# A change to a kernel

A Trainium2 kernel in raw Bass for eight cores. Each change is traced through the code before it is run; then its result is given, and at the end why.

## The inputs

The reference program's inputs, by name, type and shape, before any split over the cores:

~~~text
L0_attn_u: float32 [8, 512, 128]
L0_attn_W_in: float32 [772, 128]
L0_attn_conv_w: float32 [512, 1, 4]
L0_attn_conv_b: float32 [512]
L0_attn_W_rxbc: float32 [512, 256]
L0_attn_W_rdt: float32 [4, 256]
L0_attn_dt_bias: float32 [4]
L0_attn_A_log: float32 [4]
L0_attn_D_param: float32 [4]
L0_attn_norm_w: float32 [256]
L0_attn_W_out: float32 [128, 256]
L0_ffn_centroids: float32 [8, 128]
L0_ffn_ln_g: float32 [8, 128]
L0_ffn_ln_b: float32 [8, 128]
L0_ffn_w1: float32 [8, 512, 128]
L0_ffn_b1: float32 [8, 512]
L0_ffn_w2: float32 [8, 128, 512]
L0_ffn_b2: float32 [8, 128]
L1_attn_Wq: float32 [128, 128]
L1_attn_Wk: float32 [128, 128]
L1_attn_Wv: float32 [128, 128]
L1_ffn_cn_w1: float32 [128, 128]
L1_ffn_cn_b1: float32 [128]
L1_ffn_cn_w2: float32 [128, 64]
L1_ffn_cn_b2: float32 [64]
L1_ffn_cn_w3: float32 [64, 32]
L1_ffn_cn_b3: float32 [32]
L1_ffn_cn_w4: float32 [32, 1]
L1_ffn_cn_b4: float32 [1]
L1_ffn_gc_w1: float32 [128, 64]
L1_ffn_gc_b1: float32 [64]
L1_ffn_gc_w2: float32 [64, 32]
L1_ffn_gc_b2: float32 [32]
L1_ffn_gc_w3: float32 [32, 1]
L1_ffn_gc_b3: float32 [1]
L1_ffn_adaptive_range: float32 [1]
L2_attn_W_kqv: float32 [384, 128]
L2_ffn_gate_w: float32 [16, 128]
L2_ffn_w_gate: float32 [16, 128, 64]
L2_ffn_w_up: float32 [16, 128, 64]
L2_ffn_w_down: float32 [16, 64, 128]
L2_ffn_sw_gate: float32 [128, 64]
L2_ffn_sw_up: float32 [128, 64]
L2_ffn_sw_down: float32 [64, 128]
L3_attn_q_w: float32 [128, 128]
L3_attn_q_b: float32 [128]
L3_attn_k_w: float32 [128, 128]
L3_attn_k_b: float32 [128]
L3_attn_v_w: float32 [128, 128]
L3_attn_v_b: float32 [128]
L3_attn_out_w: float32 [128, 128]
L3_attn_out_b: float32 [128]
L3_attn_rel_embed: float32 [40, 16]
L3_attn_gru_const: float32 [1, 16, 1, 1]
L3_attn_gru_w: float32 [8, 8]
L3_attn_gru_b: float32 [8]
L3_ffn_W_exp: float32 [128, 512]
L3_ffn_b_exp: float32 [512]
L3_ffn_up_weights: float32 [9, 256, 2, 2]
L3_ffn_up_bias: float32 [512]
L3_ffn_down_weights: float32 [9, 256, 2, 2]
L3_ffn_W_con: float32 [512, 128]
L3_ffn_b_con: float32 [128]
L3_ffn_down_bias: float32 [128]
~~~

## The kernel

This version passes the check below. Parts that the changes do not touch are left out, as marked.

~~~python
from contextlib import ExitStack, contextmanager
import numpy as np
import concourse.bass as bass
from concourse import mybir
F32 = mybir.dt.float32
ACT = mybir.ActivationFunctionType
ALU = mybir.AluOpType
AX = mybir.AxisListType
P = 128
CORES = 8
NT = 512
TOK = NT
CK = TOK // P
# ... lines 14 to 23 left out
def signals(nc, *names):
    with ExitStack() as ctx:
        own = {n: ctx.enter_context(nc.semaphore(n)) for n in names}
# ... lines 27 to 34 left out
HALVES = [slice(h * TOK // 2, (h + 1) * TOK // 2) for h in range(2)]
HALF = TOK // 2
NORM = ("x_out", "n_centred", "n_squared", "n_var", "n_ln", "n_rstd", "n_out")
def norm_on_tensor(pe, s, mem, x, banks, outs_per_half):
    ps = mem["ps"]
# ... lines 40 to 46 left out
def norm_on_scalar(act, s, mem, banks):
    ps, sq, rs = mem["ps"], mem["n_sq"], mem["n_rs"]
# ... lines 49 to 51 left out
    for h, cols in enumerate(HALVES):
# ... lines 53 to 55 left out
        act.activation(rs[:, cols], rs[:, cols], ACT.Exp, scale=-0.5).then_inc(s["n_rstd"], 1)
def norm_on_vector(dve, s, mem, dst, banks):
    for h, cols in enumerate(HALVES):
        dve.wait_ge(s["n_rstd"], h + 1)
        dve.tensor_tensor(dst[:, cols], mem["ps"][banks[h]][:, 0:HALF], mem["n_rs"][:, cols], ALU.mult).then_inc(s["n_out"], 1)
NE = 8
FT = 4
NHM = 4
# ... lines 64 to 71 left out
W_PARTS = 3
# ... lines 73 to 76 left out
def layer0(nc, mem, A, x1, xn, f, pb, bias_dram, prepared, later):
    with ExitStack() as ctx:
        def sb(name, shape, dt=F32):
            return ctx.enter_context(nc.sbuf_tensor("l0_" + name, shape, dt))
# ... lines 81 to 83 left out
        m = dict(
            w_r=sb("w_r", [P, W_PARTS, 2, 4 * P], BF16), w_rdt=sb("w_rdt", [P, 2, W_PARTS, NHM], BF16), Yb=sb("Yb", [P, 2, 1 + TOK], BF16), dtb=sb("dtb", [P, CK * NHM]), a_neg=sb("a_neg", [P, CK * NHM]),
# ... lines 86 to 88 left out
            GM=sb("GM", [P, CK, NHM, P]), lda_upto=sb("lda_upto", [P, CK, NHM, P]), dtx=sb("dtx", [P, CK, DI]), dtxe=sb("dtxe", [P, CK - 1, DI]),
            S=sb("S", [P, CK - 1, DI]), E=sb("E", [P, 2, TOK]), t1=sb("t1", [P, 2, TOK]), g=sb("g", [P, 2, TOK]), rs=sb("rs", [P, TOK]),
# ... lines 91 to 94 left out
        mix = mixture_memory(sb, pb[:, :, :].rearrange("p h c -> p (h c)"), mem, A, xn, gff)
        mix["coef_dram"] = nc.dram_tensor("moe_coef", (NE, TOK), F32, kind="Internal").ap()
        routed = prepared
        if True:
            with ExitStack() as setup:
                def own_sb(name, shape, dt=F32):
                    return setup.enter_context(nc.sbuf_tensor("l0_" + name, shape, dt))
# ... lines 102 to 106 left out
                w_raw = mix["cbc"][:, 0:2, :]
                wdt_raw = own_sb("wdt_raw", [P, 2, NHM])
                prepare = prepare_memory(lambda name, shape: setup.enter_context(nc.sbuf_tensor("l3_" + name, shape, F32)), m)
                setup_stage(nc, mem, A, x0, m, start, mix, f, prepare, bias_dram, prepared, w_in, w_dt, raw, conv_w, conv_b, vec, w_out, w_raw, wdt_raw)
            out = dict(worst=worst, flag=flag, w_out=w_out, x0=x0, x1=x1, xn=xn, gate=gff, scaled=mix["sq"])
            recurrence(nc, mem, [start] * START_SWEEPS + [m] * SWEEPS, out, mix, prepared["experts_loaded"], routed, later)
# ... lines 113 to 122 left out
def halved(t):
# ... lines 124 to 126 left out
    return half.rearrange(f"p ({' '.join(dims)}) -> p {' '.join(dims)}", **dict(zip(dims[:-1], t.shape[1:-1])))
def starting_weights(pool, m, start):
# ... lines 129 to 136 stand in the diff
    k, side = g // 2, g % 2
    return [(FT3 * g + b, k, side, b, k if side == UP else INNER - 1 - k) for b in range(FT3)]
def block_of(k, side, b):
    return FT3 * (2 * k + side) + b
def across(dve, s, done, step, coef, stage_coef, far, src, dst, width):
    for b in range(FT3):
        dve.tensor_scalar(dst[:, b, 0:width], src[:, b, 0:width], coef(0, stage_coef, b), None, ALU.mult).then_inc(s["scaled_across"], 1)
    for b in range(FT3):
        dve.wait_ge(s["scaled_across"], FT3 * step + b + 1)
        dve.scalar_tensor_tensor(dst[:, b, 0:width], src[:, b ^ far, 0:width], coef(1, stage_coef, b), dst[:, b, 0:width], ALU.mult, ALU.add).then_inc(s[done], 1)
def setup_stage(nc, mem, A, x0, m, start, w, f, memory, bias_dram, signal, w_in, w_dt, raw, conv_w, conv_b, vec, w_out, w_raw, wdt_raw):
    ps = mem["ps"]
    pin, zs, xn = m["pin"], m["zs"], w["xn"]
    aff, affx, ea, key, rank, coef_e = (w[n] for n in ("aff", "affx", "ea", "key", "rank", "coef"))
    up, down, tmp, swap, mats, coef, rel_embed, onehot, rows = (memory[k] for k in ("up", "down", "tmp", "swap", "mats", "coef", "rel_embed", "onehot", "rows"))
# ... lines 152 to 193 stand in the diff
            sp.dma_start(mem["centre"][:, :], A["centre"]).then_inc(s["centre_loaded"], 16)
            sp.dma_start(coef[:, :, :, :, :], A["l3_coef"]).then_inc(s["down_loaded"], 16)
            sp.dma_start(down[:, :, :], A["l3_down"]).then_inc(s["down_loaded"], 16)
            sp.dma_start(swap[:, :, :], A["swap"]).then_inc(s["swap_loaded"], 16)
            sp.dma_start(up[:, :, :], A["l3_up"]).then_inc(s["up_loaded"], 16)
            for dst, src in w["loads"][:MIX_FIRST]:
                sp.dma_start(dst, src).then_inc(signal["moe_loaded"], 16)
            for dst, src in ((w_in[:, :, :], A["w_in"]), (conv_w[:, :, :], A["conv_w"]), (conv_b[:, :], A["conv_b"])):
                sp.dma_start(dst, src).then_inc(s["in_loaded"], 16)
            sp.dma_start(mem["ident"][:, :], A["ident"]).then_inc(s["ident_loaded"], 16)
            for dst, src in ((vec[:, :], A["vec"]), (w_raw, A["w_r"]), (wdt_raw[:, :, :], A["w_rdt"]), (w_out[:, :, :], A["w_out"]), (w_dt[:, :], A["w_dt"]),
                             (m["dtb"][:, :], A["dt_bias"]), (m["a_neg"][:, :], A["A_log"]), (m["upto"][:, :], A["upto"]), (m["after"][:, :], A["after"])):
# ... lines 206 to 218 stand in the diff
            sp.dma_start(bias_dram, rows[:, :]).then_inc(signal["bias_stored"], 16)
            sp.wait_ge(signal["bias_stored"], 16)
        LOADED = 16 * 9
        @block.gpsimd
        def _(pool):
# ... lines 224 to 227 left out
            for r in raw:
                pool.memset(r[:, 0:3], 0.0).then_inc(s["raw_zero"], 1)
# ... lines 230 to 237 stand in the diff
                pool.wait_ge(s["wdt"], 2 * part + 1)
                pool.tensor_copy(m["w_rdt"][:, :, part, :], wdt_raw[:, :, :]).then_inc(s["wdt"], 1)
# ... lines 240 to 251 stand in the diff
                if k >= 3:
                    pe.wait_ge(s["newest"], k - 2)
                pe.matmul(ps[IN_BANK[k]][:, :], w_in[:, k, :], xn[:, :], start=True, stop=True).then_inc(s["projected"], 1)
            def bias_row(c):
# ... lines 256 to 258 left out
                else:
                    pe.wait_ge(s["row_done"], c)
                pe.matmul(ps[ROW_BANK][0:NH, :], rel_embed[:, :], onehot[:, c * 512:(c + 1) * 512], start=True, stop=True).then_inc(s["row_mm"], 1)
# ... lines 262 to 264 left out
            norm_on_tensor(pe, s, mem, x0, NORM_BANKS, 0)
            pe.wait_ge(s["up_loaded"], 16)
# ... lines 267 to 303 stand in the diff
            last.then_inc(s["dt_mm"], 1)
            mix(pe, 7)
            bias_row(1)
            for g in range(8, GROUPS_OF_BLOCKS):
                mix(pe, g)
        @block.scalar
        def _(act):
            def projected(k):
                act.wait_ge(s["projected"], k + 1)
                act.activation(raw[k][:, 3:], ps[IN_BANK[k]][:, :], ACT.Copy).then_inc(s["moved_in"], 1)
                act.activation(pin[:, k, :], ps[IN_BANK[k]][:, :], ACT.Identity, scale=conv_w[:, k, 3:4], bias=conv_b[:, k:k + 1]).then_inc(s["newest"], 1)
            def row_moved(c):
                act.wait_ge(s["row_mm"], c + 1)
                act.activation(rows[:, c * 512:(c + 1) * 512], ps[ROW_BANK][0:NH, :], ACT.Copy).then_inc(s["row_done"], 1)
            act.preload_act_table_set("natural_log_exp_and_others")
            act.wait_ge(s["set"], 2)
# ... lines 320 to 327 stand in the diff
            act.activation(ea[:, :, :], aff[:, :, :], ACT.Exp, scale=-1.0).then_inc(s["ea_done"], 1)
# ... lines 329 to 335 stand in the diff
            act.activation(w["rstd"], w["rstd"], ACT.Exp, scale=-0.5).then_inc(s["ln_rs"], 1)
            act.wait_ge(s["pick_mm"], 1)
# ... lines 338 to 359 stand in the diff
                act.activation(zs[:, j, :], ps[IN_BANK[4 + j]][:, :], ACT.Silu).then_inc(s["z_done"], 1)
            act.preload_act_table_set("natural_log_exp_and_others")
        @block.vector
        def _(dve):
# ... lines 364 to 374 left out
            def down_coef(which, st, b):
                return coef[:, DOWN, OWN if which == 0 else INTO, st, b:b + 1]
            dve.wait_ge(s["down_loaded"], 32)
            across(dve, s, "across", 0, down_coef, NST - 1, 1 << (NST - 1 - INNER), down, tmp, P)
            dve.wait_ge(s["across"], FT3)
# ... lines 380 to 384 left out
            dve.tensor_tensor(w["xh"], xn[:, :], ps[MEAN_BANK][:, :], ALU.subtract).then_inc(s["ln_c"], 1)
            dve.wait_ge(s["aff_mm"], 1)
            dve.tensor_copy(aff[:, :, :], ps[SMALL_BANK][:, 0:CK * NE].rearrange("p (t e) -> p t e", t=CK)).then_inc(s["a1"], 1)
            dve.wait_ge(s["a1"], 1)
            dve.tensor_reduce(affx[:, :], aff[:, :, :], AX.X, ALU.max).then_inc(s["mx"], 1)
            dve.wait_ge(s["mx"], 1)
            dve.tensor_tensor(key[:, :, :], aff[:, :, :], affx[:, :, None].to_broadcast([P, CK, NE]), ALU.is_equal).then_inc(s["eq"], 1)
            dve.wait_ge(signal["moe_loaded"], 16 * MIX_FIRST)
# ... lines 393 to 397 left out
            dve.tensor_tensor(key[:, :, :], key[:, :, :], affx[:, :, None].to_broadcast([P, CK, NE]), ALU.is_equal).then_inc(s["oh"], 1)
# ... lines 399 to 410 left out
            dve.wait_ge(s["ln_c"], 1)
            dve.wait_ge(s["ln_rs"], 1)
            dve.tensor_tensor(w["xh"], w["xh"], w["rstd"], ALU.mult).then_inc(s["xh_done"], 1)
# ... lines 414 to 416 left out
            for h in range(2):
                dve.tensor_scalar(w_raw[:, h, :], w_raw[:, h, :], vec[:, 2 + h:3 + h], None, ALU.mult).then_inc(s["scaled"], 1)
# ... lines 419 to 430 left out
def hidden_input(act, w, e):
    t = w["h"][:, e, :] if e < FT else w["tmp"][e % 2]
    return act.activation(t, w["xh"], ACT.Identity, scale=w["ln_g"][:, e:e + 1], bias=w["ln_b"][:, e:e + 1])
def mixture_memory(sb, lent, mem, A, xn, gff):
    w = dict(xn=xn, gff=gff)
    at = 0
    for name, shape in (("w1", (NE, FT * P)), ("w2", (NE, FT, P)), ("cbc", (NE, TOK)), ("h", (FT, TOK))):
# ... lines 438 to 441 left out
    w.update(
        xe=sb("xe", [P, NE, TOK]), xh=mem["ln_xc"][:, :, :].rearrange("p k t -> p (k t)"),
        sq=mem["ln_sq"][:, :, :].rearrange("p k t -> p (k t)"), rstd=mem["ln_rs"][:, :, :].rearrange("p k t -> p (k t)"),
        cent=sb("cent", [P, NE]), ln_g=sb("ln_g", [P, NE]), ln_b=sb("ln_b", [P, NE]), b1=sb("b1", [NE, FT * P]), b2=sb("b2", [P, NE]),
        rank=sb("rank", [P, CK, NE]), aff=sb("aff", [P, CK, NE]), affx=sb("affx", [P, CK]), ea=sb("ea", [P, CK, NE]), key=sb("key", [P, CK, NE]),
        coef=sb("coef", [P, CK, NE]), coefT=sb("coefT", [NE, TOK]), pickT=sb("pickT", [NE, TOK]))
    w["tmp"] = (w["sq"], w["rstd"])
    w["loads"] = [(w["cent"][:, :], A["cent"]), (w["rank"][:, :, :], A["rank"]), (w["ln_g"][:, :], A["ln_g"]), (w["ln_b"][:, :], A["ln_b"]),
                  (w["b1"][:, :], A["b1"]), (w["b2"][:, :], A["b2"]), (w["w1"][:, :, :], A["w1"]), (w["w2"][:, :, :, :], A["w2"])]
    return w
MIX_FIRST = 4
# ... lines 453 to 461 stand in the diff
def finished(done):
    return [n for n in range(FT) if UPS * (n + 1) - 1 in done], [e for e in range(NE) if ALL_UPS + FT * (e + 1) - 1 in done]
def weighable(k):
    return range(max(0, units(k, "head").stop - ALL_UPS) // FT) if k in FILL else range(NE)
def newly_weighable(k):
    return weighable(k)[len(weighable(k - 1)) if k else 0:]
PER_SWEEP = dict(dt_mm=1, pre_mm=4, dt_sum=1, dt_pre=1, pre_done=4, dtr_done=1, act_done=4, g_mm=1, bT_mm=1, bT_done=1, xT_mm=1, dt_w_done=4,
                 dt_abs_done=1, dt_exp=1, dt_log=1, dt_done=1, lda_done=1, small_mm=1, small_moved=1, small_done=1, upto_done=4,
                 rep_done=1, d_mm=4, decay_done=4, Gm_done=1, GM_done=4, dtx_done=4, dt_end_done=1, dtxe_done=3, e_mm=2, E_done=2, st_mm=3, s_mul=2,
# ... lines 471 to 477 stand in the diff
    ps = mem["ps"]
    LAST = len(sweeps) - 1
    from_zero = w is not None
    def is_low(k):
        return "low" in sweeps[k]
# ... lines 483 to 501 left out
    def per_head(a, c):
        return a[:, c * NHM:(c + 1) * NHM][:, :, None].to_broadcast([P, NHM, HF])
# ... lines 504 to 507 left out
    with stage(nc, *PER_SWEEP, *(MIXED if w else ()), *(ENDING if out else ())) as (block, s):
        def need(engine, name, k, i):
            engine.wait_ge(s[name], count(name, k, i))
        if w is not None:
# ... lines 512 to 518 stand in the diff
        @block.tensor
        def _(pe):
            def unit(n):
                if n < ALL_UPS:
                    f, e = n // UPS, n % UPS
                    bank = ps[UP_BANKS[f % 2]]
# ... lines 525 to 531 stand in the diff
                else:
                    e, f = (n - ALL_UPS) // FT, (n - ALL_UPS) % FT
                    if f == 0 and e >= 2:
                        pe.wait_ge(s["weighted"], e - 1)
                    pe.wait_ge(s["h_done"], FT if e or f == FT - 1 else max(f + 1, FT - 1 + e % 2))
                    last = pe.matmul(ps[UP_BANKS[e % 2]][:, :], w["w2"][:, e, f, :], w["h"][:, f, :], start=(f == 0), stop=(f == FT - 1))
                    if f == FT - 1:
                        last.then_inc(s["down_mm"], 1)
            def fill(k, place):
                if w is not None:
                    for n in units(k, place):
                        unit(n)
            def sweep(k, m):
                w_r, w_rdt, Yb, av, lda, lda_upto, bT, dtx, dtxe, S, GM = (m[n] for n in (
                    "w_r", "w_rdt", "Yb", "act", "lda", "lda_upto", "bT", "dtx", "dtxe", "S", "GM"))
                fed = k or not from_zero
# ... lines 548 to 552 left out
                def feed_back(q):
                    if k:
                        need(pe, "fed_back", k - 1, q + 1)
                    for n, p in enumerate(PRE):
                        for h in range(2):
                            for part in range(parts):
                                last = pe.matmul(ps[n][:, HALVES[q]], w_r[:, part, h, p * P:(p + 1) * P], Yb[:, h, HALVES[q]],
                                                 start=(h == 0 and part == 0), stop=(h == 1 and part == parts - 1), skip_group_check=True)
                        if q:
# ... lines 562 to 567 stand in the diff
                        for h in range(2):
# ... lines 569 to 571 left out
                if w is not None and k == 0:
                    pe.wait_ge(loaded, 16 * (len(w["loads"]) - MIX_FIRST))
                fill(k, "head")
                need(pe, "lda_done", k, 1)
                pe.matmul(small_bank[:, 0:HN], m["after"][:, :], lda[:, :], start=True, stop=True)
                pe.matmul(small_bank[:, HN:2 * HN], m["ones"][:, :], lda[:, :], start=True, stop=True).then_inc(s["small_mm"], 1)
                def log_decays(c):
                    need(pe, "upto_done", k, c + 1)
                    if c >= 2:
                        need(pe, "decay_done", k, c - 1)
                    elif fed:
# ... lines 583 to 590 stand in the diff
                    last = turn(ps[4][:, chunk(c)], av[:, B_T, chunk(c)])
                last.then_inc(s["bT_mm"], 1)
                need(pe, "act_done", k, 2)
# ... lines 594 to 599 stand in the diff
                    need(pe, "act_done", k, 3 + j)
# ... lines 601 to 606 stand in the diff
                def chunk_state(c):
# ... lines 608 to 639 left out
                def mean_square(q):
                    need(pe, "sq_done", k, q + 1)
                    need(pe, "s_done", k, q + 2)
                    for j in range(2):
                        last = pe.matmul(ps[4 + q][:, 0:HALF], m["ones"][:, :], m["t1"][:, j, HALVES[q]], start=(j == 0), stop=(j == 1))
                    last.then_inc(s["ms_mm"], 1)
                own_chunks(0)
                past_chunks(0)
# ... lines 648 to 656 stand in the diff
            if True:
                g = sweeps[LAST]["g"]
# ... lines 659 to 664 left out
                pe.transpose(ps[1][0:1, 0:P], out["worst"][:, :], mem["ident"][:, :]).then_inc(s["worst_mm"], 1)
# ... lines 666 to 674 stand in the diff
                cols = HALVES[j]
                pool.tensor_tensor(sweeps[k]["Y"][:, :, cols], sweeps[k]["Y"][:, :, cols], sweeps[k]["Yb"][:, :, 1 + cols.start:1 + cols.stop], ALU.add).then_inc(s["y_kept"], 1)
            def add_expert(e):
                pool.wait_ge(s["weighted"], e + 1)
# ... lines 679 to 685 stand in the diff
                    pool.tensor_tensor(m["lda_upto"][:, c, :, :], m["upto"][:, None, :].to_broadcast([P, NHM, P]),
                                       m["lda"][:, c * NHM:(c + 1) * NHM][:, :, None].to_broadcast([P, NHM, P]), ALU.mult).then_inc(s["upto_done"], 1)
                pool.tensor_copy(m["lda_rep"][:, :, :], m["lda"][:, NHM:][:, :, None].to_broadcast([P, HN - NHM, HF])).then_inc(s["rep_done"], 1)
                if k and not is_low(k - 1):
# ... lines 690 to 704 stand in the diff
                if e < NE - 1:
# ... lines 706 to 709 left out
        def _(act):
            def hidden(f):
                act.wait_ge(s["up_mm"], f + 1)
                act.activation(w["h"][:, f, :], ps[UP_BANKS[f % 2]][:, :], ACT.Relu).then_inc(s["h_done"], 1)
            def filled(k, place):
                if w is not None:
                    for f in finished(units(k, place))[0]:
                        hidden(f)
# ... lines 718 to 723 stand in the diff
                need(act, "dt_w_done", k, 4)
                act.activation(dt_abs[:, :], dt_w[:, :], ACT.Abs).then_inc(s["dt_abs_done"], 1)
                need(act, "dt_abs_done", k, 1)
                act.activation(dt_abs[:, :], dt_abs[:, :], ACT.Exp, scale=-1.0).then_inc(s["dt_exp"], 1)
# ... lines 728 to 730 left out
                filled(k, "head")
                for n, p in enumerate(PRE):
                    if fed:
                        need(act, "pre_done", k, n + 1)
                    act.activation(av[:, p, :], (av if fed and is_low(k) else m["pin"])[:, p, :], ACT.Silu).then_inc(s["act_done"], 1)
# ... lines 736 to 738 left out
                for c in range(CK):
                    if c == 2:
                        need(act, "bT_mm", k, 1)
                        act.activation(m["bT"][:, :, :].rearrange("p c n -> p (c n)"), ps[4][:, 0:BT_COLS], ACT.Copy).then_inc(s["bT_done"], 1)
                    need(act, "d_mm", k, c + 1)
                    act.activation(m["decay"][:, c, :, :].rearrange("p h t -> p (h t)"), ps[D_BANK[c]][:, :], ACT.Exp).then_inc(s["decay_done"], 1)
                filled(k, "cross")
                for q in range(2):
                    need(act, "e_mm", k, q + 1)
                    act.activation(E[:, :, PAST[q]], past(q), ACT.Exp).then_inc(s["E_done"], 1)
# ... lines 749 to 758 stand in the diff
                        act.activation(m["Y"][:, j, :], m["Yb"][:, j, 1:], ACT.Copy).then_inc(s["y_kept"], 1)
                filled(k, "own")
# ... lines 761 to 771 stand in the diff
                if w is not None:
# ... lines 773 to 778 left out
                t1, Yb = sweeps[LAST]["t1"], sweeps[LAST]["Yb"]
                for q, cols in enumerate(HALVES):
                    act.wait_ge(s["diff"], q + 1)
                    act.activation(Yb[:, :, 1 + cols.start:1 + cols.stop], t1[:, :, cols], ACT.Copy).then_inc(s["fed_back"], 1)
        @block.vector
        def _(dve):
            def weigh(e):
                dve.wait_ge(s["down_mm"], e + 1)
                dve.wait_ge(routed["spread"], 16)
                if e >= 2:
                    dve.wait_ge(s["summed"], e - 1)
                dve.scalar_tensor_tensor(w["tmp"][e % 2], ps[UP_BANKS[e % 2]][:, :], w["b2"][:, e:e + 1], w["cbc"][:, e, :],
                                         ALU.add, ALU.mult).then_inc(s["weighted"], 1)
            def sweep(k, m):
                fed = k or not from_zero
# ... lines 794 to 858 left out
                def decay_times_BC(c):
                    need(dve, "decay_done", k, c + 1)
                    dve.tensor_tensor(GM[:, c, :, :], decay[:, c, :, :], Gm[:, c, :][:, None, :].to_broadcast([P, NHM, P]), ALU.mult).then_inc(s["GM_done"], 1)
# ... lines 862 to 879 left out
                def fed_back(q):
                    cols = HALVES[q]
                    after = slice(1 + cols.start, 1 + cols.stop)
                    scale = rs[:, cols][:, None, :].to_broadcast([P, 2, HALF])
                    need(dve, "rs_done", k, q + 1)
                    need(dve, "g_done", k, q + 1)
                    if low:
                        dve.tensor_tensor(m["Yb"][:, :, after], g[:, :, cols], scale, ALU.mult).then_inc(s["fed_back"], 1)
# ... lines 888 to 929 left out
                    dve.tensor_tensor(out["scaled"][:, cols], ps[0][:, cols], out["gate"][:, cols], ALU.mult).then_inc(s["scaled"], 1)
# ... lines 931 to 944 left out
def layout_l0(i, A):
    A["x0"] = i["L0_attn_u"].transpose(0, 2, 1)
    order = [3, 2, 0, 1]
    W = i["L0_attn_W_in"]
# ... lines 949 to 971 left out
def layer1(nc, mem, x, xn, xb, W, f, stacks, all_loaded, bias_loads, lent_load):
    with ExitStack() as ctx:
        def sb(name, shape, dt=F32):
            return ctx.enter_context(nc.sbuf_tensor("l1_" + name, shape, dt))
# ... lines 976 to 984 left out
def attend_and_couple(nc, mem, x, xn, xb, W, f, t, stacks, all_loaded, bias_loads, lent_load):
    ps = mem["ps"]
# ... lines 987 to 999 left out
    with stage(nc, *NORM, "scaled_across", "across", "up_turned", "up_done", "up_read", "gm_done", "half_done", "arc_done", "base_done", "gc_mm", "gc_act", "mm", "acted", "twisted", "fixed_done", "tw_done", "read",
# ... lines 1001 to 1012 left out
        def _(pe):
            def layer(c, l, chunks=range(PIECES)):
                for k in chunks:
# ... lines 1016 to 1022 left out
                    src = xn[:, HALVES[k]] if l == 0 else hid[0:rows[l - 1], k, :]
# ... lines 1024 to 1200 left out
                    dve.tensor_tensor(g[:, k - 1, :], g[:, k - 1, :], ps[tile_bank[k - 1]][:, 0:P], ALU.mult).then_inc(s["scaled"], 1)
# ... lines 1202 to 1244 left out
def cut_part(act, s, t, side, part, copy=ACT.Copy):
# ... lines 1246 to 1253 left out
def parts_in_dram(nc, name):
    return (nc.dram_tensor(name + "_q", (PARTS, HD, NH, NT), mybir.dt.bfloat16, kind="Internal").ap(),
            nc.dram_tensor(name + "_k", (HD, PARTS, NH, NT), mybir.dt.bfloat16, kind="Internal").ap())
# ... lines 1257 to 1290 left out
SCORE_BANKS, TURN_BANKS, OUT_BANK = (0, 1, 2, 6), (3, 4, 7), 5
RING_TILES = 7
NBUF, NTURN, LEAD = len(SCORE_BANKS), len(TURN_BANKS), len(SCORE_BANKS) - 1
# ... lines 1294 to 1312 left out
def copy_out(engine, n, s, mem, t, causal):
# ... lines 1314 to 1318 left out
    src = mem["ps"][TURN_BANKS[n % NTURN]][:, 0:k].rearrange("p (j q) -> p j q", q=P)
    dst = t["PT"][:, m % 2, c, 0:k // P, :]
# ... lines 1321 to 1324 left out
def heads_on_tensor(pe, s, mem, t, stacks, signal, causal, last_bank_free=None):
    ps, vm, PT, sc = mem["ps"], t["vm"], t["PT"], t["sc"]
# ... lines 1327 to 1370 left out
        last = pe.transpose(mem["ps"][3][0:NH, i * P:(i + 1) * P], t["rinv"][:, i, :], mem["ident"][:, :])
# ... lines 1372 to 1434 left out
            dve.tensor_tensor_reduce(sc[:, n % RING_TILES, 0:k], mem["ps"][SCORE_BANKS[n % NBUF]][:, 0:k], b, 1.0, 3e38, ALU.add, ALU.min,
                                     nmax[:, n:n + 1]).then_inc(s["sc_done"], 1)
# ... lines 1437 to 1444 left out
    return dict(sc=sc, gb=gb, f32=sc[:, 0:2, :], vb=sc[:, 2, :].rearrange("p (j e) -> p j e", j=TILES), rb=gb[:, 0, :], rT=gb[0:NH, 1, :],
                parts=sb("parts", [P, 2, PARTS, NT], mybir.dt.bfloat16), vm=sb("vm", [P, GROUPS, TILES, P]), PT=sb("PT", [P, 2, GROUPS, TILES, P]),
                nmax=sb("nmax", [P, NH * TILES]), rsum=sb("rsum", [P, TILES, NH]), rinv=sb("rinv", [P, TILES, NH]))
def layer2(nc, mem, x, xn, xa, W, stacks, lent_loaded):
    ps = mem["ps"]
    NE, TOPK, NPAIR = 16, 8, 8
    with ExitStack() as ctx:
        def sb(name, shape, dt=F32):
            return ctx.enter_context(nc.sbuf_tensor("l2_" + name, shape, dt))
# ... lines 1454 to 1456 left out
        wq, wk, wv, spread, gate_w, wg, wu, wd = (W[k] for k in (
# ... lines 1458 to 1475 left out
        with stage(
# ... lines 1477 to 1499 left out
            def _(pe):
                def up(e):
# ... lines 1502 to 1508 left out
                def down(e):
# ... lines 1510 to 1665 left out
                    dve.tensor_tensor(sq[:, CHUNKS[k]], sq[:, CHUNKS[k]], sat[:, CHUNKS[k]], ALU.mult).then_inc(s["scaled"], 1)
# ... lines 1667 to 1691 left out
FT3 = H3 // P
NST = 9
INNER = 7
# ... lines 1695 to 1698 left out
    return dict(w_up=sb("w_up", [P, H3]), w_down=sb("w_down", [P, FT3, P]), hbias=sb("hbias", [P, FT3]))
def prepare_memory(sb, lent):
# ... lines 1701 to 1705 left out
    up, down, tmp = view("g", FT3, P + 1), view("rs", FT3, P), view("S", FT3, P + 1)
    swap = view("act", INNER, P)
    mats = lent["GM"]
# ... lines 1709 to 1712 left out
    return dict(up=up, down=down, tmp=tmp, swap=swap, mats=mats, coef=coef, rel_embed=rel_embed, onehot=onehot, rows=rows)
# ... lines 1714 to 1721 left out
def layer3(nc, mem, x, xn, W, stacks, f, pb, prepared, out):
    ps = mem["ps"]
    with ExitStack() as ctx:
        def sb(name, shape, dt=F32):
            return ctx.enter_context(nc.sbuf_tensor("l3_" + name, shape, dt))
        sat, fout = sb("sat", [P, TOK]), sb("fout", [P, TOK])
        wq, wk, wv, wo, bvec, gw, gb, gconst, flip, spread = (W[k] for k in (
# ... lines 1729 to 1740 left out
        with stage(
# ... lines 1742 to 1760 left out
            def _(pe):
                def up(i):
# ... lines 1763 to 1874 left out
                    dve.tensor_tensor(sat[:, CHUNKS[k]], sat[:, CHUNKS[k]], fout[:, CHUNKS[k]], ALU.mult).then_inc(s["scaled"], 1)
                    dve.wait_ge(s["scaled"], NCHK + k + 1)
                    dve.tensor_tensor(x[:, CHUNKS[k]], x[:, CHUNKS[k]], sat[:, CHUNKS[k]], ALU.add).then_inc(s["x_out"], 1)
def layout_l3(i, A):
# ... lines 1879 to 1897 left out
    up = np.concatenate([i["L3_ffn_W_exp"].T, i["L3_ffn_b_exp"][:, None]], axis=1)
# ... lines 1899 to 1902 left out
    j, st = np.arange(H3)[None, :], np.arange(NST)[:, None]
    side = (j >> st) & 1
# ... lines 1905 to 1915 left out
def shared_memory(nc, ctx, A):
    def sb(name, shape, dt=F32):
        return ctx.enter_context(nc.sbuf_tensor(name, shape, dt))
    mem = dict(
        ps=[ctx.enter_context(nc.psum_tensor(f"bank{i}", [P, 512], F32)) for i in range(8)],
# ... lines 1921 to 1928 left out
def program(nc, A, out):
    with ExitStack() as ctx:
# ... lines 1931 to 1936 left out
        W = {n: ctx.enter_context(nc.sbuf_tensor("w_" + n, list(A[n].shape), F32)) for n in LATER}
        later = [(W[n][tuple(slice(None) for _ in A[n].shape)], A[n], prepared["weights_loaded"]) for n in LATER if n != LENT]
        f["up_inner"] = W[LENT][:, :, :].rearrange("p a b -> p (a b)")[:, 0:FT3 * (P + 1)].rearrange("p (a b) -> p a b", a=FT3)
        pb = ctx.enter_context(nc.sbuf_tensor("l3_position_bias", [P, NH, PBW], F32))
# ... lines 1941 to 1970 left out
~~~

## The check

Each version is built for the chip and then run in the instruction-level simulator with its race detector on. The run must end, and the outputs must be finite and agree with the reference within bounds. A version can fail by a data race, a semaphore race, a deadlock, NaN or inf, wrong values, a read of memory that it has not written, or a refusal by the build. The simulator fills memory that was never written with NaN and refuses most reads of bytes that still belong to an earlier tile. The race detector takes semaphore waits and drains, with what follows from them, as order. Queue order serves between TensorE's matmuls and transposes, except in the row-tile case below; on another engine it does not order a compute instruction's write after an earlier compute instruction's read, whatever the distance. It also counts as data races, when nothing orders them, two engines on one PSUM bank and 32-partition quadrant, reads included; two matmuls from different row tiles of one tiling mode into one bank and quadrant; and two Pool instructions in which different Q7 cores both read or both write the same 16 partitions, the cores being counted from each operand's start partition. A wait on an engine's compute instruction covers its earlier compute instructions. Most reads of SBUF or PSUM bytes last written under another tensor's name are refused, padding included.

## Change 1, to the kernel above

~~~diff
--- before.py
+++ after.py
@@ -129,8 +129,8 @@
     for k in START_WEIGHTS[1:]:
         whole = tuple(slice(None) for _ in m[k].shape)
         pool.tensor_copy(start[k][whole], m[k][whole])
-ROUTED = ("pick_done", "pick_stored", "pick_spread", "ct_done", "stored", "spread", "t_ready")
-BUTTERFLY_BANKS = (5, 6, 7)
+ROUTED = ("rest", "xe_done", "pick_done", "pick_stored", "pick_spread", "ct_done", "stored", "spread", "t_ready")
+BUTTERFLY_BANKS = ((6, 7), (4, 5))
 OWN, FROM, INTO = 0, 1, 2
 UP, DOWN = 0, 1
 def butterfly_blocks(g):
@@ -152,42 +152,45 @@
     GROUPS_OF_BLOCKS = 2 * INNER
     NORM_BANKS = (0, 1, 2, 3)
     IN_BANK = (0, 1, 2, 0, 1, 2)
-    MEAN_BANK, SMALL_BANK, ROW_BANK = 4, 3, 0
+    MEAN_BANK, SMALL_BANK, ROW_BANK = 3, 3, 0
     def width(side):
         return P + 1 if side == UP else P
     with stage(nc, *NORM, "x_loaded", "centre_loaded", "ident_loaded", "down_loaded", "swap_loaded", "up_loaded", "rows_loaded", "in_loaded", "mixer_loaded", "set",
-               "crossed_up", "crossed_down", "mixed", "moved", "across", "scaled_across", "row_mm", "row_done",
+               "crossed_up", "crossed_down", "crossed_late", "mixed", "moved", "across", "scaled_across", "row_mm", "row_done", "r_parts",
                "raw_zero", "expd", "scaled", "projected", "dt_mm", "moved_in", "newest", "conv", "ln_mm", "ln_c", "ln_sq", "ln_ln", "ln_rs", "xh_done",
                "aff_mm", "a1", "ea_done", "a2", "mx", "eq", "k2", "oh", "coef_done", "pick_mm", "ct_mm", "wdt", "z_done") as (block, s):
-        crossed = ("crossed_up", "crossed_down")
-        def make_mats(engine, g):
+        ON_GPSIMD = 3
+        def mixed_at(side, b):
+            return ps[BUTTERFLY_BANKS[side][b // 2]][:, (b % 2) * (P + 1):(b % 2) * (P + 1) + width(side)]
+        def make_mats(engine, g, by_act):
             for n, k, side, b, st in butterfly_blocks(g):
                 if k >= 2:
                     engine.wait_ge(s["mixed"], block_of(k - 2, side, b) + 1)
                 scale = coef[:, side, INTO if side == UP else FROM, st, b:b + 1]
                 dst = mats[:, 2 * (k % 2) + side, b, :]
-                if side == UP:
-                    engine.activation(dst, swap[:, st, :], ACT.Copy, scale=scale).then_inc(s["crossed_up"], 1)
+                if by_act:
+                    engine.activation(dst, swap[:, st, :], ACT.Copy, scale=scale).then_inc(s["crossed_up" if side == UP else "crossed_late"], 1)
                 else:
                     engine.tensor_tensor(dst, swap[:, st, :], scale.to_broadcast([P, P]), ALU.mult).then_inc(s["crossed_down"], 1)
         def mix(pe, g):
             for n, k, side, b, st in butterfly_blocks(g):
-                pe.wait_ge(s[crossed[side]], FT3 * k + b + 1)
-                if n >= len(BUTTERFLY_BANKS):
-                    pe.wait_ge(s["moved"], n - len(BUTTERFLY_BANKS) + 1)
+                if side == DOWN and k >= ON_GPSIMD:
+                    pe.wait_ge(s["crossed_late"], FT3 * (k - ON_GPSIMD) + b + 1)
+                else:
+                    pe.wait_ge(s["crossed_up" if side == UP else "crossed_down"], FT3 * k + b + 1)
                 if k:
-                    pe.wait_ge(s["moved"], block_of(k - 1, side, b) + 1)
+                    pe.wait_ge(s["moved"], block_of(k - 1, side, b | 1) + 1)
                 elif side == DOWN:
                     pe.wait_ge(s["across"], 2 * FT3)
-                pe.matmul(ps[BUTTERFLY_BANKS[n % 3]][:, 0:width(side)], mats[:, 2 * (k % 2) + side, b, :], (up if side == UP else down)[:, b, 0:width(side)],
+                pe.matmul(mixed_at(side, b), mats[:, 2 * (k % 2) + side, b, :], (up if side == UP else down)[:, b, 0:width(side)],
                           start=True, stop=True).then_inc(s["mixed"], 1)
         def move(dve, g):
             for n, k, side, b, st in butterfly_blocks(g):
                 state = up if side == UP else down
                 new = state if k < INNER - 1 else f["up_inner"] if side == UP else f["w_down"]
-                dve.wait_ge(s["mixed"], n + 1)
+                dve.wait_ge(s["mixed"], block_of(k, side, b | 1) + 1)
                 dve.scalar_tensor_tensor(new[:, b, 0:width(side)], state[:, b, 0:width(side)], coef[:, side, OWN, st, b:b + 1],
-                                         ps[BUTTERFLY_BANKS[n % 3]][:, 0:width(side)], ALU.mult, ALU.add).then_inc(s["moved"], 1)
+                                         mixed_at(side, b), ALU.mult, ALU.add).then_inc(s["moved"], 1)
         @block.sync
         def _(sp):
             sp.dma_start(x0[:, :], A["x0"]).then_inc(s["x_loaded"], 16)
@@ -206,13 +209,15 @@
                 sp.dma_start(dst, src).then_inc(s["mixer_loaded"], 16)
             sp.dma_start(rel_embed[:, :], A["rel_embed"]).then_inc(s["rows_loaded"], 16)
             sp.dma_start(onehot[:, :], A["bucket_onehot"]).then_inc(s["rows_loaded"], 16)
-            for dst, src in w["loads"][MIX_FIRST:]:
+            for dst, src in w["loads"][MIX_FIRST:-1]:
                 sp.dma_start(dst, src).then_inc(signal["experts_loaded"], 16)
             pick_dram = nc.dram_tensor("moe_pick", (NE, TOK), F32, kind="Internal").ap()
             sp.wait_ge(signal["pick_done"], 1)
             sp.dma_start(pick_dram, w["pickT"][:, :]).then_inc(signal["pick_stored"], 16)
             sp.wait_ge(signal["pick_stored"], 16)
             sp.dma_start(w["xe"][:, :, :], pick_dram.partition_broadcast(P)).then_inc(signal["pick_spread"], 16)
+            for dst, src in w["loads"][-1:]:
+                sp.dma_start(dst, src).then_inc(signal["experts_loaded"], 16)
             sp.wait_ge(signal["ct_done"], 1)
             sp.dma_start(w["coef_dram"], w["coefT"][:, :]).then_inc(signal["stored"], 16)
             sp.wait_ge(s["row_done"], 2)
@@ -230,8 +235,8 @@
             pool.memset(m["Yb"][:, :, 0:1], 0.0)
             pool.wait_ge(s["down_loaded"], 32)
             pool.wait_ge(s["swap_loaded"], 16)
-            make_mats(pool, 1)
-            make_mats(pool, 3)
+            make_mats(pool, 1, False)
+            make_mats(pool, 3, False)
             pool.wait_ge(s["mixer_loaded"], LOADED)
             pool.tensor_tensor(wdt_raw[:, :, :], wdt_raw[:, :, :], vec[:, 2:4][:, :, None].to_broadcast([P, 2, NHM]), ALU.mult).then_inc(s["wdt"], 1)
             for part in range(W_PARTS):
@@ -240,12 +245,18 @@
                 if part < W_PARTS - 1:
                     pool.wait_ge(s["wdt"], 2 * part + 2)
                     pool.tensor_tensor(wdt_raw[:, :, :], wdt_raw[:, :, :], m["w_rdt"][:, :, part, :], ALU.subtract).then_inc(s["wdt"], 1)
-            make_mats(pool, 5)
-            for g in range(7, GROUPS_OF_BLOCKS, 2):
-                make_mats(pool, g)
+            make_mats(pool, 5, False)
+            pool.wait_ge(s["r_parts"], 1)
+            pool.tensor_tensor(w_raw, w_raw, m["w_r"][:, 0, :, :], ALU.subtract).then_inc(s["r_parts"], 1)
             pool.wait_ge(s["ident_loaded"], 16)
             pool.wait_ge(s["set"], 3)
             starting_weights(pool, m, start)
+            pool.wait_ge(s["r_parts"], 3)
+            pool.tensor_tensor(m["w_r"][:, 2, :, :], w_raw, m["w_r"][:, 1, :, :], ALU.subtract).then_inc(signal["rest"], 1)
+            pool.wait_ge(signal["pick_spread"], 16)
+            for e in range(FT):
+                pool.wait_ge(signal["t_ready"], e + 1)
+                pool.tensor_tensor(w["xe"][:, e, :], w["xe"][:, e, :], w["h"][:, e, :], ALU.mult).then_inc(signal["xe_done"], 1)
         @block.tensor
         def _(pe):
             def project(k):
@@ -267,37 +278,40 @@
             mix(pe, 0)
             pe.wait_ge(s["n_out"], 2)
             pe.matmul(ps[MEAN_BANK][:, :], mem["ones_mean"][:, :], xn[:, :], start=True, stop=True).then_inc(s["ln_mm"], 1)
+            mix(pe, 1)
             pe.wait_ge(signal["moe_loaded"], 16 * MIX_FIRST)
+            pe.wait_ge(s["ln_c"], 1)
             for t in range(CK):
                 last = pe.matmul(ps[SMALL_BANK][:, t * NE:(t + 1) * NE], xn[:, t * P:(t + 1) * P], w["cent"][:, :], start=True, stop=True)
             last.then_inc(s["aff_mm"], 1)
-            mix(pe, 1)
             pe.wait_ge(s["in_loaded"], 48)
             project(0)
             project(1)
             mix(pe, 2)
             pe.wait_ge(s["ln_sq"], 1)
+            pe.wait_ge(s["a1"], 1)
             pe.matmul(ps[MEAN_BANK][:, :], mem["ones_mean"][:, :], w["sq"], start=True, stop=True).then_inc(s["ln_mm"], 1)
+            project(2)
+            mix(pe, 3)
             pe.wait_ge(s["oh"], 1)
+            pe.wait_ge(s["ln_ln"], 1)
             pe.wait_ge(s["ident_loaded"], 16)
             for t in range(CK):
                 last = pe.transpose(ps[SMALL_BANK][0:NE, t * P:(t + 1) * P], key[:, t, :], mem["ident"][:, :])
             last.then_inc(s["pick_mm"], 1)
-            project(2)
-            mix(pe, 3)
             project(3)
             mix(pe, 4)
             project(4)
             mix(pe, 5)
             project(5)
             pe.wait_ge(s["coef_done"], 1)
-            pe.wait_ge(s["ln_ln"], 1)
+            pe.wait_ge(signal["pick_done"], 1)
             for t in range(CK):
                 last = pe.transpose(ps[MEAN_BANK][0:NE, t * P:(t + 1) * P], coef_e[:, t, :], mem["ident"][:, :])
             last.then_inc(s["ct_mm"], 1)
             bias_row(0)
             mix(pe, 6)
-            pe.wait_ge(signal["pick_done"], 1)
+            pe.wait_ge(signal["ct_done"], 1)
             pe.wait_ge(s["mixer_loaded"], LOADED)
             for c in range(CK):
                 last = pe.matmul(ps[SMALL_BANK][:, c * NHM:(c + 1) * NHM], xn[:, c * P:(c + 1) * P], w_dt[:, :], start=True, stop=True)
@@ -320,8 +334,8 @@
             norm_on_scalar(act, s, mem, NORM_BANKS)
             act.wait_ge(s["down_loaded"], 32)
             act.wait_ge(s["swap_loaded"], 16)
-            make_mats(act, 0)
-            make_mats(act, 2)
+            make_mats(act, 0, True)
+            make_mats(act, 2, True)
             act.wait_ge(s["ln_c"], 1)
             act.activation(w["sq"], w["xh"], ACT.Square).then_inc(s["ln_sq"], 1)
             act.wait_ge(s["a1"], 1)
@@ -329,7 +343,7 @@
             act.wait_ge(s["in_loaded"], 48)
             projected(0)
             projected(1)
-            make_mats(act, 4)
+            make_mats(act, 4, True)
             act.wait_ge(s["ln_mm"], 2)
             act.activation(w["rstd"], ps[MEAN_BANK][:, :], ACT.Ln, bias=mem["eps"][:, 0:1]).then_inc(s["ln_ln"], 1)
             act.wait_ge(s["ln_ln"], 1)
@@ -338,22 +352,27 @@
             act.activation(w["pickT"][:, :], ps[SMALL_BANK][0:NE, :], ACT.Copy).then_inc(signal["pick_done"], 1)
             projected(2)
             projected(3)
-            make_mats(act, 6)
+            make_mats(act, 6, True)
+            make_mats(act, 7, True)
+            act.wait_ge(s["scaled"], 2)
+            for h in range(2):
+                last = act.activation(m["w_r"][:, 0, h, :], w_raw[:, h, :], ACT.Copy)
+            last.then_inc(s["r_parts"], 1)
+            act.wait_ge(s["xh_done"], 1)
+            for e in range(FT):
+                hidden_input(act, w, e).then_inc(signal["t_ready"], 1)
             act.wait_ge(s["mixer_loaded"], LOADED)
             act.activation(m["a_neg"][:, :], m["a_neg"][:, :], ACT.Exp).then_inc(s["expd"], 1)
             act.wait_ge(s["ct_mm"], 1)
             act.activation(w["coefT"][:, :], ps[MEAN_BANK][0:NE, :], ACT.Copy).then_inc(signal["ct_done"], 1)
             row_moved(0)
-            make_mats(act, 8)
+            make_mats(act, 8, True)
+            make_mats(act, 9, True)
             row_moved(1)
-            act.wait_ge(s["scaled"], 2)
-            for h in range(2):
-                act.activation(m["w_r"][:, 0, h, :], w_raw[:, h, :], ACT.Copy)
-            make_mats(act, 10)
-            act.wait_ge(s["xh_done"], 1)
-            for e in range(FT):
-                hidden_input(act, w, e).then_inc(signal["t_ready"], 1)
-            make_mats(act, 12)
+            act.wait_ge(s["r_parts"], 2)
+            act.activation(m["w_r"][:, 1, :, :], w_raw, ACT.Copy).then_inc(s["r_parts"], 1)
+            for g in range(10, GROUPS_OF_BLOCKS):
+                make_mats(act, g, True)
             act.preload_act_table_set("silu_and_others")
             for j in range(2):
                 act.wait_ge(s["projected"], 5 + j)
@@ -453,9 +472,10 @@
 UPS = NE + 1
 ALL_UPS = FT * UPS
 UNITS = ALL_UPS + NE * FT
-FILL = {0: dict(cross=1, own=4, tail=4, after=3), 1: dict(head=3, cross=2, own=3, tail=4, after=2), 2: dict(head=3, cross=2, own=1, tail=4, after=1),
-        3: dict(head=3, cross=1, own=1, tail=3), 4: dict(head=3, cross=1, own=1, tail=3), 5: dict(head=3, cross=1, own=1, tail=3), 6: dict(head=3, cross=1, tail=3)}
-PLACES = ("head", "cross", "own", "tail", "after")
+FILL = {0: dict(cross=4, own=5, tail=6), 1: dict(fed=1, head=3, cross=3, own=4, tail=3), 2: dict(fed=1, head=3, cross=2, own=3, tail=3),
+        3: dict(fed=1, head=2, cross=1, own=2, tail=2), 4: dict(fed=1, head=2, cross=1, own=1, tail=2), 5: dict(fed=1, head=2, own=1, tail=2),
+        6: dict(head=2, cross=1, own=1, tail=2)}
+PLACES = ("fed", "head", "cross", "own", "tail")
 def units(k, place):
     first = sum(FILL.get(i, {}).get(q, 0) for i in range(k + 1) for q in PLACES if i < k or PLACES.index(q) < PLACES.index(place))
     return range(first, first + FILL.get(k, {}).get(place, 0))
@@ -471,7 +491,7 @@
                  s_done=3, intra_mm=2, inter_mm=2, t_mul=2, skip_done=2, t_add=2, g_done=2, sq_done=2, ms_mm=2, ln_done=2, rs_done=2, y_done=2, fed_back=2, y_kept=2)
 EXACT = ("dt_sum", "y_done", "y_kept")
 FED_BACK = ("dt_mm", "pre_mm", "dt_pre", "pre_done")
-MIXED = ("rest", "mid", "xe_done", "up_mm", "h_done", "down_mm", "weighted", "summed")
+MIXED = ("up_mm", "h_done", "down_mm", "weighted", "summed")
 ENDING = ("diff", "worst_done", "worst_mm", "out_mm", "gated", "gate_done", "scaled", "flag_done", *NORM)
 NORM_BANKS = (2, 3, 4, 5)
 def recurrence(nc, mem, sweeps, out, w=None, loaded=None, routed=None, later=()):
@@ -512,7 +532,7 @@
             @block.sync
             def _(sp):
                 sp.wait_ge(routed["stored"], 16)
-                sp.wait_ge(s["rest"], 2)
+                sp.wait_ge(routed["rest"], 1)
                 sp.dma_start(w["cbc"][:, :, :], w["coef_dram"].partition_broadcast(P)).then_inc(routed["spread"], 16)
                 for dst, src, done in later:
                     sp.dma_start(dst, src).then_inc(done, 16)
@@ -525,7 +545,7 @@
                     if f >= 2 and e == 0:
                         pe.wait_ge(s["h_done"], f - 1)
                     if e < NE:
-                        pe.wait_ge(s["xe_done"], e + 1)
+                        pe.wait_ge(routed["xe_done"], e + 1)
                         pe.matmul(bank[:, :], w["w1"][:, e, f * P:(f + 1) * P], w["xe"][:, e, :], start=(e == 0), stop=False)
                     else:
                         pe.matmul(bank[:, :], w["b1"][:, f * P:(f + 1) * P], w["pickT"][:, :], start=False, stop=True).then_inc(s["up_mm"], 1)
@@ -562,6 +582,7 @@
                             last.then_inc(s["pre_mm"], 1)
                 if fed:
                     feed_back(0)
+                    fill(k, "fed")
                     if k:
                         need(pe, "fed_back", k - 1, 2)
                     for c in range(CK):
@@ -583,8 +604,6 @@
                         need(pe, "pre_done", k, c + 1)
                     pe.matmul(ps[D_BANK[c]][:, :], m["after"][:, :], lda_upto[:, c, :, :].rearrange("p h t -> p (h t)"),
                               start=True, stop=True).then_inc(s["d_mm"], 1)
-                log_decays(0)
-                log_decays(1)
                 need(pe, "act_done", k, 1)
                 need(pe, "small_moved", k, 1)
                 for c in range(CK - 1):
@@ -594,6 +613,7 @@
                 for c in range(CK):
                     last = pe.matmul(ps[5][:, chunk(c)], av[:, B_T, chunk(c)], av[:, C_T, chunk(c)], start=True, stop=True)
                 last.then_inc(s["g_mm"], 1)
+                log_decays(0)
                 if fed:
                     need(pe, "pre_done", k, 4)
                 for j in range(2):
@@ -601,6 +621,7 @@
                     for c in range(CK):
                         last = turn(xT_bank(c)[:, j * P:(j + 1) * P], av[:, X_T[j], chunk(c)])
                 last.then_inc(s["xT_mm"], 1)
+                log_decays(1)
                 log_decays(2)
                 log_decays(3)
                 fill(k, "cross")
@@ -648,9 +669,8 @@
                 fill(k, "own")
                 own_chunks(1)
                 past_chunks(1)
+                mean_square(0)
                 fill(k, "tail")
-                mean_square(0)
-                fill(k, "after")
                 mean_square(1)
             for k, m in enumerate(sweeps):
                 sweep(k, m)
@@ -666,9 +686,8 @@
         @block.gpsimd
         def _(pool):
             def picked_input(e):
-                t = w["h"][:, e, :] if e < FT else w["tmp"][e % 2]
                 pool.wait_ge(routed["t_ready"], e + 1)
-                pool.tensor_tensor(w["xe"][:, e, :], w["xe"][:, e, :], t, ALU.mult).then_inc(s["xe_done"], 1)
+                pool.tensor_tensor(w["xe"][:, e, :], w["xe"][:, e, :], w["tmp"][e % 2], ALU.mult).then_inc(routed["xe_done"], 1)
             def keep(k, j):
                 need(pool, "fed_back", k, j + 1)
                 need(pool, "y_kept", k, 0)
@@ -679,7 +698,6 @@
                 if e:
                     pool.wait_ge(s["summed"], e)
                 pool.tensor_tensor(w["gff"][:, :], (w["gff"] if e else w["xn"])[:, :], w["tmp"][e % 2], ALU.add).then_inc(s["summed"], 1)
-            w_raw, w_r = (w["cbc"][:, 0:2, :], sweeps[0]["w_r"]) if w is not None else (None, None)
             for k, m in enumerate(sweeps):
                 need(pool, "lda_done", k, 1)
                 for c in range(CK):
@@ -690,15 +708,8 @@
                     for j in range(2):
                         keep(k - 1, j)
                 if w is not None and k == 0:
-                    pool.wait_ge(routed["pick_spread"], 16)
-                    for e in range(FT):
-                        picked_input(e)
-                    pool.tensor_tensor(w_raw, w_raw, w_r[:, 0, :, :], ALU.subtract).then_inc(s["rest"], 1)
                     for e in range(FT, NE):
                         picked_input(e)
-                    pool.wait_ge(s["mid"], 1)
-                    pool.wait_ge(s["rest"], 1)
-                    pool.tensor_tensor(w_r[:, 2, :, :], w_raw, w_r[:, 1, :, :], ALU.subtract).then_inc(s["rest"], 1)
                 for e in newly_weighable(k) if w is not None else ():
                     add_expert(e)
             for e in newly_weighable(LAST + 1) if w is not None else ():
@@ -718,6 +729,7 @@
             def sweep(k, m):
                 fed = k or not from_zero
                 av, dt_w, dt_abs, small, E, t1, g, rs = (m[n] for n in ("act", "dt_w", "dt_abs", "small", "E", "t1", "g", "rs"))
+                filled(k, "fed")
                 if fed:
                     need(act, "dt_pre", k, 1)
                 act.activation(dt_abs[:, :], m["dtr" if fed and is_low(k) else "dt_raw"][:, :], ACT.Exp, scale=-1.0).then_inc(s["dtr_done"], 1)
@@ -749,10 +761,8 @@
                 if w is not None and k == 0:
                     for e in range(FT, FT + 2):
                         hidden_input(act, w, e).then_inc(routed["t_ready"], 1)
-                    act.wait_ge(s["rest"], 1)
-                    act.activation(sweeps[0]["w_r"][:, 1, :, :], w["cbc"][:, 0:2, :], ACT.Copy).then_inc(s["mid"], 1)
                     for e in range(FT + 2, NE):
-                        act.wait_ge(s["xe_done"], e - 1)
+                        act.wait_ge(routed["xe_done"], e - 1)
                         hidden_input(act, w, e).then_inc(routed["t_ready"], 1)
                 if w is not None and k == START_SWEEPS:
                     for j in range(2):
@@ -761,11 +771,11 @@
                 for q, cols in enumerate(HALVES):
                     need(act, "g_done", k, q + 1)
                     act.activation(t1[:, :, cols], g[:, :, cols], ACT.Square).then_inc(s["sq_done"], 1)
-                    filled(k, "after" if q else "tail")
                     need(act, "ms_mm", k, q + 1)
                     act.activation(rs[:, cols], ps[4 + q][:, 0:HALF], ACT.Ln, bias=mem["eps"][:, 0:1], scale=1.0 / DI).then_inc(s["ln_done"], 1)
                     need(act, "ln_done", k, q + 1)
                     act.activation(rs[:, cols], rs[:, cols], ACT.Exp, scale=-0.5).then_inc(s["rs_done"], 1)
+                filled(k, "tail")
             for k, m in enumerate(sweeps):
                 sweep(k, m)
             if True:
~~~

### Trace

1. Hunks in order.
 - `ROUTED` gains `rest` and `xe_done`. `BUTTERFLY_BANKS` becomes (6,7) for UP and (4,5) for DOWN.
 - Setup: `MEAN_BANK` goes from 4 to 3, equal to `SMALL_BANK`. New semaphores are `crossed_late` and `r_parts`; `mixed_at` puts two blocks in one bank.
 - `make_mats`: DOWN blocks from k=3 go to ScalarE. `mix` and `move` wait on pairs (`b | 1`).
 - SP: the w2 load moves behind the `xe` spread.
 - Pool: remainders of `w_r` and the first four `xe` products now run in setup.
 - PE: `mix(1)`, `project(2)` and `mix(3)` move up; bank 3 gets new guards.
 - ACT: groups 7, 9, 11 and 13 are added; the `w_r` parts and `hidden_input` move.
 - Recurrence: new `FILL` with place `fed` and without `after`; `log_decays(0)` and `(1)` move later; `mean_square(0)` precedes the tail; pick and remainder code leaves.

2. Bank layout. `b // 2` indexes two banks, so `FT3` is 4. Columns are 0..129 and 129..258, inside 512. Two `start=True` matmuls share a bank: the second clears the written-bits, but the Trainium skill's PSUM page says data stays, and each block is one complete matmul, so nothing is lost.

3. Can VectorE read bank 6 while PE writes its other half? `move` waits for `block_of(k, side, b | 1) + 1`: for b=0, k=0, that is mixed ≥ 2, so both writes are over. The next writer, g=2 b=0, waits moved ≥ 2, after both reads. A middle group, g=5 b=2, waits moved ≥ 4*3+3+1 = 16; g=13 b=3 waits 48. Each pair is closed both ways.

4. Bank 3 is now shared by six users. The norm uses it first; `n_out` ≥ 2 precedes the mean matmul. The affinity matmul waits `ln_c`, the variance matmul waits `a1`, the pick transposes wait `ln_ln`, the coef transposes wait `pick_done`, and the dt matmul waits `ct_done`. Each wait is on the preceding printed reader. No bank conflict here.

5. Do the moved PE groups create a cycle? The old `mix(g)` demanded moved up to 4g+1; the new one demands 4g-4. `mix(1)` needs only `crossed_down` and `across` ≥ 8. Old `mix(0)` already needed a move before `ln_mm`, so `move(0)` comes ahead of `ln_c`. `mix(3)` needs moved 8. Old `mix(2)` needed moved 9 before the second `ln_mm`, so moves 1 and 2 sit on VectorE before `dve.wait_ge(s["ln_rs"], 1)`. They need mixed 12, now issued before that matmul. If they stand before `oh`, mixed 12 still precedes the `oh` wait.

6. `mats` slots. `make_mats(7)` writes slot 3, formerly Pool's k=1 slot, after mixed ≥ 13..16. PE had waited `crossed_down` for those, so Pool's write and PE's read are both ordered. Counts: `crossed_down` ends at 12, `crossed_late` at 16; the `mix` threshold for k=3, b=0 is 1 and for k=6, b=3 is 16. Each semaphore has one incrementing engine.

7. ACT now blocks on `scaled` ≥ 2 after group 7. As far as ScalarE's work goes, PE can meanwhile go through `mix(6)`, whose `crossed_up` 16 is made; then it needs `ct_done`, which is behind ACT's wait. A VectorE `move(7)`, or a wait on `expd`, placed before `scaled` would therefore hang. Lines 399-410 and 414-416 are left out, so VectorE's exact position is not shown. Old constraints force only the early moves before `ln_rs`, so no cycle is visible.

8. Later ACT: groups 8 and 9 need mixed up to 24, issued by `mix(5)` before the coef transposes. `row_moved(1)` needs `bias_row(1)`, after `mix(7)`, whose `crossed_late` 4 was already made. `r_parts` ≥ 2 comes from Pool after its group 5, whose `mixed` need is at most 8. Groups 12 and 13 need `mix(8)` and `mix(9)`, whose mats are earlier. That order is acyclic in the printed code.

9. `w_r` splitting. ACT writes part 0 and raises `r_parts` to 1; Pool subtracts in place, 2; ACT writes part 1, 3; Pool writes part 2 and raises `rest`. The chain covers every read and write of `w_raw`, and Pool's second read of it is behind a transitive wait, so Pool's missing order between cores is no matter. The `cbc` DMA waits `routed["rest"]` ≥ 1, later than all `w_raw` readers. The removed `mid` and `rest` waits are replaced by this chain.

10. `xe` and `h`. `hidden_input` follows `xh_done`, and VectorE had waited `moe_loaded` 64 before that, so `ln_g` and `ln_b` are present. Pool waits `pick_spread` 16 and `t_ready` e+1. `xe_done` reaches 4 in setup and 8 in the recurrence. `h[f]` is overwritten only after `up_mm`, which needs all eight `xe_done`. The w2 load keeps `experts_loaded` at four DMAs, and PE waits 64.

11. `FILL` totals: 15+14+12+8+7+6+6 = 68 = `UNITS`. Unit 8 ends in own of k=0, 17 in head of k=1, 26 in tail of k=1, 35 in own of k=2; each is in a place that ACT visits with `filled`. Unit 27 (f=3) needs `h_done` 2, given at k=1 head. Unit 39 needs 4, given at k=2 own, before that tail. No hidden unit ends in `fed`.

12. Own of k=0 needs `xe_done` 8. ACT issues `hidden_input` for 4..7 after the E exponentials and before `filled(k, "own")`; Pool answers after its `rep_done`. The old own place already needed `xe_done` 5 after the same point, so PE is past `e_mm`.

13. Does weighing keep up? Heads stop at 44, 52, 59, 64 for k=3..6, so `weighable` gives 2, 4, 5, 7. Unit 44 (k=3 cross) needs weighted 1; 48 needs 2; 52 needs 3; 56 (`fed`, k=5) needs 4; 60 needs 5; 64 (k=6 cross) needs 6. All are reached. Old unit 64 lay in a head and needed weighted 6 from that same sweep, so VectorE weighs early enough for a cross. VectorE's calls are left out; a use of the place "after" there would break the build, but none is printed.

14. `log_decays(0)` now follows `g_mm` and `(1)` follows xT. Neither bT, G nor xT waits for a decay, and ACT takes decay 0 and 1 before the bT copy as before, so there is no cycle. `D_BANK` and `xT_bank` definitions are left out. `mean_square(0)` moved ahead of the fills only; the ACT tail `hidden` calls now follow `ms_mm`, and PE's tail does not need them (step 11).

15. Weighing: every printed chain closes. The riskiest new access is the shared bank 3, closed by `pe.wait_ge(signal["ct_done"], 1)` and its siblings. The main residual danger is a hang through the earlier `scaled` wait of step 7, which rests on unseen lines. The forecast is a pass.

Verdict before the run: it passes the check (chance of passing: 77 in 100).

### Result

The version passed the check. It also gave the right result on a Trainium2 chip.

## Why change 1 passed

A near version failed with a semaphore race:

~~~text
SemaphoreRace: Activation (I-437) increments semaphore 133:crossed_down from 12 to 13 and is not ordered after PE (I-245)'s wait for it >= 9, which can be met by Pool (I-124) (incremented it to 9) and also by this update: on hardware the wait may pass after either.
~~~

From that version to this one:

~~~diff
--- before.py
+++ after.py
@@ -157,8 +157,8 @@
         return P + 1 if side == UP else P
     with stage(nc, *NORM, "x_loaded", "centre_loaded", "ident_loaded", "down_loaded", "swap_loaded", "up_loaded", "rows_loaded", "in_loaded", "mixer_loaded", "set",
-               "crossed_up", "crossed_down", "mixed", "moved", "across", "scaled_across", "row_mm", "row_done", "r_parts",
+               "crossed_up", "crossed_down", "crossed_late", "mixed", "moved", "across", "scaled_across", "row_mm", "row_done", "r_parts",
                "raw_zero", "expd", "scaled", "projected", "dt_mm", "moved_in", "newest", "conv", "ln_mm", "ln_c", "ln_sq", "ln_ln", "ln_rs", "xh_done",
                "aff_mm", "a1", "ea_done", "a2", "mx", "eq", "k2", "oh", "coef_done", "pick_mm", "ct_mm", "wdt", "z_done") as (block, s):
-        crossed = ("crossed_up", "crossed_down")
+        ON_GPSIMD = 3
         def mixed_at(side, b):
             return ps[BUTTERFLY_BANKS[side][b // 2]][:, (b % 2) * (P + 1):(b % 2) * (P + 1) + width(side)]
@@ -170,10 +170,13 @@
                 dst = mats[:, 2 * (k % 2) + side, b, :]
                 if by_act:
-                    engine.activation(dst, swap[:, st, :], ACT.Copy, scale=scale).then_inc(s[crossed[side]], 1)
+                    engine.activation(dst, swap[:, st, :], ACT.Copy, scale=scale).then_inc(s["crossed_up" if side == UP else "crossed_late"], 1)
                 else:
-                    engine.tensor_tensor(dst, swap[:, st, :], scale.to_broadcast([P, P]), ALU.mult).then_inc(s[crossed[side]], 1)
+                    engine.tensor_tensor(dst, swap[:, st, :], scale.to_broadcast([P, P]), ALU.mult).then_inc(s["crossed_down"], 1)
         def mix(pe, g):
             for n, k, side, b, st in butterfly_blocks(g):
-                pe.wait_ge(s[crossed[side]], FT3 * k + b + 1)
+                if side == DOWN and k >= ON_GPSIMD:
+                    pe.wait_ge(s["crossed_late"], FT3 * (k - ON_GPSIMD) + b + 1)
+                else:
+                    pe.wait_ge(s["crossed_up" if side == UP else "crossed_down"], FT3 * k + b + 1)
                 if k:
                     pe.wait_ge(s["moved"], block_of(k - 1, side, b | 1) + 1)
~~~

PE's `mix` must know which engine built each DOWN block, because Pool builds groups 1, 3 and 5 (k=0..2) and ScalarE now builds groups 7, 9, 11 and 13 (k=3..6). The line that keeps this right is `pe.wait_ge(s["crossed_late"], FT3 * (k - ON_GPSIMD) + b + 1)`, with ScalarE's `s["crossed_up" if side == UP else "crossed_late"]`. `crossed_down` is then raised by Pool alone, to 12; `crossed_late` by ScalarE alone, to 16.

In the near version both engines raised `crossed_down`. The wait for >= 9 is FT3*2+0+1, likely the first block of group 5. The increment from 12 to 13 is likely the first block of `make_mats(act, 7, True)`. For that block `make_mats` waits mixed >= 13, that is PE's group 3, and the latest PE work that ScalarE has waited for before it is `project(3)` (projected >= 4), which PE issues before `mix(4)`; neither puts it after PE's group 5 wait or after Pool's group 5 increments, which that wait counts.

The message gives part of the rule: the increment "is not ordered after" the wait. It is not ordered after the increments that the wait counted, so the wait may pass after either. Were ScalarE early, its count could stand in for Pool's missing block and PE could take a block that is not built; that was not run. `r_parts` is also raised by two engines, but there each increment waits for the one before.

The trace in hindsight. Step 6 decides it: `crossed_down` ends at 12, `crossed_late` at 16, "Each semaphore has one incrementing engine". The last step named bank 3 as the riskiest access; the near run points to step 6 instead.

Two false steps. Step 4: "shared by six users"; the users are norm, mean, affinity, variance, pick, coef and dt, seven. Step 13: "Old unit 64 lay in a head"; the old sums 12+14+11+8+8+8 = 61 put units 61 to 63 in the head of k=6 and unit 64 in its cross, so the conclusion stands.

Steps 5, 7, 13 and 14 rested partly on left-out lines. The pass settles step 7's doubt about a hang at `scaled` for this run.

To carry over. When part of a loop's producing work moves to a second engine, check whether both engines raise the semaphore that the consumer counts; unless each later increment is ordered after the consumer's earlier waits or after the increments that those waits counted, give the second engine its own semaphore with a threshold counted from its own first block.
